# A change to a kernel

A Trainium2 kernel in Tile. Each change is traced through the code before it is run; then its result is given, and at the end why.

## The inputs

From the reference program:

~~~python
kernel_name = 'mk_hybrid_d2_jaxref_r8_632e92'
~~~

The reference program's inputs, by name, type and shape:

~~~text
L0_attn_a_X: float32 [2, 1024, 256]
L0_attn_a_Wq: float32 [256, 512]
L0_attn_a_Wk: float32 [256, 256]
L0_attn_a_Wv: float32 [256, 256]
L0_attn_a_Wo: float32 [512, 256]
L0_attn_b_Wq: float32 [256, 256]
L0_attn_b_Wk: float32 [256, 64]
L0_attn_b_Wv: float32 [256, 64]
L0_attn_b_Wproj: float32 [256, 256]
L0_ffn_W1: float32 [512, 256]
L0_ffn_b1: float32 [512]
L0_ffn_W2: float32 [512, 512]
L0_ffn_b2: float32 [512]
L0_ffn_W3: float32 [256, 512]
L0_ffn_b3: float32 [256]
L1_attn_a_Wq: float32 [256, 512]
L1_attn_a_Wk: float32 [256, 128]
L1_attn_a_Wv: float32 [256, 64]
L1_attn_a_Wo: float32 [256, 256]
L1_attn_a_lq1: float32 [16, 16]
L1_attn_a_lq2: float32 [16, 16]
L1_attn_a_lk1: float32 [16, 16]
L1_attn_a_lk2: float32 [16, 16]
L1_attn_a_rms_w: float32 [16]
L1_attn_b_Wq: float32 [256, 256]
L1_attn_b_Wk: float32 [256, 256]
L1_attn_b_Wv: float32 [256, 256]
L1_attn_b_Wo: float32 [256, 256]
L1_attn_b_Wbeta: float32 [256, 16]
L1_attn_b_ln_w: float32 [16, 16]
L1_attn_b_ln_b: float32 [16, 16]
L1_attn_b_Wg1: float32 [256, 16]
L1_attn_b_Wg2: float32 [16, 256]
L1_attn_b_norm_w: float32 [256]
L1_ffn_gate_W_packed: int32 [2048, 128]
L1_ffn_gate_scales: float32 [2048, 8]
L1_ffn_up_W_packed: int32 [2048, 128]
L1_ffn_up_scales: float32 [2048, 8]
L1_ffn_down_W_packed: int32 [256, 1024]
L1_ffn_down_scales: float32 [256, 64]
~~~

## The kernel

This version passes the check below. Parts that the changes do not touch are left out, as marked.

~~~python
import math
from contextlib import ExitStack
import numpy as np
import concourse.bass as bass
import concourse.tile as tile
from concourse import mybir
from concourse.masks import make_identity
F32 = mybir.dt.float32
I32 = mybir.dt.int32
BF16 = mybir.dt.bfloat16
AF = mybir.ActivationFunctionType
ALU = mybir.AluOpType
# ... lines 13 to 15 left out
B, T, C = 2, 1024, 256
NT = B * T
P = 128
NTT = NT // P
NB = T // P
# ... lines 21 to 30 left out
def interleave_into(out, a, b):
    interleave([lambda x=x: out.append(x) for x in a], [lambda x=x: out.append(x) for x in b])
class Net:
    def __init__(self, ctx, tc, ins):
        self.tc, self.nc, self.ins = tc, tc.nc, ins
        self._flip = 0
        self.const = ctx.enter_context(tc.tile_pool(name="const", bufs=1))
# ... lines 38 to 44 left out
    def make_constants(self):
        nc, const = self.nc, self.const
        self.ident = const.tile([P, P], F32, name="ident")
# ... lines 48 to 75 left out
    def load_w(self, pool, name, parts, engine=None):
        kc = parts[0].shape[0] // P
        n = sum(p.shape[1] for p in parts)
        w = pool.tile([P, kc, n], F32, name=name)
        at = 0
# ... lines 81 to 106 left out
    def layernorm_T(self, pool, work, psum, by_parity=False):
        nc = self.nc
        xT = pool.tile([P, 2, NT], F32, name="xnT")
        for b in range(B):
            st = work.tile([P, NB, 6], F32, tag="ln_st", name="ln_st")
            mv = work.tile([P, NB, 2], F32, tag="ln_mv", name="ln_mv")
# ... lines 113 to 118 left out
            for i in range(0, NB, 2):
                pt = psum.tile([P, 2, 2 * P], F32, tag="ln_t", name="ln_t")
                for j in range(2):
                    xn = work.tile([P, C], F32, tag="ln_xn", name="ln_xn")
# ... lines 123 to 126 left out
                    for kc in range(2):
                        src = xn[:, kc::2] if by_parity else xn[:, kc * P : (kc + 1) * P]
# ... lines 129 to 150 left out
    def layernorm_stats(self, work, tiles):
        nc = self.nc
        st = work.tile([P, B, 6], F32, tag="ln_st", name="ln_st")
        mv = work.tile([P, B, 2], F32, tag="ln_mv", name="ln_mv")
        for b, tt in enumerate(tiles):
            nc.vector.bn_stats(st[:, b, :], self.x[:, tt, :])
            nc.vector.bn_aggr(mv[:, b, :], st[:, b, :])
        mean = mv[:, :, 0]
        nc.gpsimd.tensor_scalar(mean, mean, -1.0, 1.0, ALU.mult, ALU.mult)
        return mv
    def layernorm_apply(self, work, tiles, mv, bufs=2):
        nc = self.nc
        rstd = self.rsqrt(work, mv[:, :, 1], 1.0, 1e-5, "ln")
        xn = work.tile([P, B, C], F32, tag="ln_xn", name="ln_xn", bufs=bufs)
        for b, tt in enumerate(tiles):
            nc.gpsimd.tensor_scalar(
                xn[:, b], self.x[:, tt, :], mv[:, b, 0:1], rstd[:, b : b + 1],
                ALU.add, ALU.mult,
            )
        return xn
    def layernorm_rows(self, work, tiles):
        return self.layernorm_apply(work, tiles, self.layernorm_stats(work, tiles))
    def layernorm_turn(self, work, pt, xn, by_parity, on_vector=False):
        nc = self.nc
        for b in range(B):
            for kc in range(2):
                src = xn[:, b, kc::2] if by_parity else xn[:, b, kc * P : (kc + 1) * P]
                nc.tensor.transpose(pt[:, kc, b * P : (b + 1) * P], src, self.ident)
        xT = work.tile([P, 2, B * P], F32, tag="xT", name="xT")
        if on_vector:
            nc.vector.tensor_scalar_mul(xT, pt, -1.0)
        else:
            nc.scalar.activation(xT, pt, AF.Copy, scale=-1.0)
        return xT
    def project(self, out, xT, tt, w, lo, hi):
        n = w.shape[1]
        for kc in range(n):
            self.nc.tensor.matmul(
                out, xT[:, kc, tt * P : (tt + 1) * P], w[:, kc, lo:hi],
                start=(kc == 0), stop=(kc == n - 1),
            )
    def add_projected(self, psum, work, y, i, tt, wo, bufs, bufs_t):
        nc = self.nc
        n = wo.shape[1]
        pt = psum.tile([P, 4, P], F32, tag="tp", name="yt_ps", bufs=bufs_t)
        for j in range(n):
            nc.tensor.transpose(pt[:, j, :], y[:, i, j * P : (j + 1) * P], self.ident)
        yT = work.tile([P, n, P], F32, tag="yT", name="yT")
        self.copy(yT, pt[:, 0:n, :])
        po = psum.tile([P, C], F32, tag="proj", name="po", bufs=bufs)
        for j in range(n):
            nc.tensor.matmul(po, yT[:, j, :], wo[:, j, :], start=(j == 0), stop=(j == n - 1))
        nc.vector.tensor_tensor(self.x[:, tt, :], self.x[:, tt, :], po, ALU.add)
    def rope(self, work, src, heads, d, cos, sin, halves, adds, tag, bufs=1):
# ... lines 205 to 207 left out
        s3 = src.rearrange("p (h d) -> p h d", d=d)
        nc.vector.tensor_tensor(
            t1, s3, cos.unsqueeze(1).to_broadcast([P, heads, d]), ALU.mult
        )
        for j in range(2):
            if halves:
                here = slice(j * d // 2, (j + 1) * d // 2)
                there = slice((1 - j) * d // 2, (2 - j) * d // 2)
            else:
                here, there = slice(j, d, 2), slice(1 - j, d, 2)
            nc.vector.tensor_tensor(
                t2[:, :, here], s3[:, :, there],
                sin[:, here].unsqueeze(1).to_broadcast([P, heads, d // 2]), ALU.mult,
            )
        for out, view in adds:
            nc.gpsimd.tensor_tensor(out, view(t1), view(t2), ALU.add)
# ... lines 224 to 229 stand in the diff
        for w in weights:
            at += w
            upto = round(len(pieces) * at / total)
            out.append(pieces[done:upto])
            done = upto
        return out
    def token_inputs(self, work, bank, tiles, made):
        def stats():
            made["mv"] = self.layernorm_stats(work, tiles)
        def rows():
            made["xn"] = self.layernorm_apply(work, tiles, made["mv"])
        def turn():
# ... lines 242 to 248 stand in the diff
            work = ctx.enter_context(tc.tile_pool(name="a_work", bufs=2))
            ps = ctx.enter_context(tc.tile_pool(name="a_ps", bufs=1, space=PSUM))
            ones = big.tile([P, 32], F32, name="ones")
            nc.gpsimd.memset(ones, 1.0)
            ctx.enter_context(self.in_order())
# ... lines 254 to 289 stand in the diff
        NH, NKV, HD = 16, 8, 32
# ... lines 291 to 305 stand in the diff
                            "p (s r) d -> p s r d", r=2)) for u in range(2)], "rq", 2)
        def keys(j, made):
# ... lines 308 to 330 stand in the diff
                nc.tensor.matmul(
                    po, shared["yT"][:, n, j * P : (j + 1) * P], wo[:, n, :],
                    start=(n == 0), stop=(n == 3),
                )
            xs = self.x[:, b * NB + 4 * c + j, :]
            nc.vector.tensor_tensor(xs, xs, po, ALU.add)
        def round_(u, r, kb):
            own = type("round", (), {})()
            q0 = max(512 * c, kb * P)
            m, off = 512 * (c + 1) - q0, q0 - 512 * c
            own.columns, own.last = m, kb == end
            def scores():
                pr = own.pr = work.tile([P, 4, 512], F32, tag="pr", name="pr", bufs=4)
                tiles = [
                    ps.tile([P, 2, 512], F32, tag="s", name="s", bufs=2) for _ in range(2)
                ]
# ... lines 347 to 353 stand in the diff
                for h in range(2):
                    nc.scalar.activation(
                        halves[h], tiles[h][:, :, 0:m], AF.Tanh, scale=1.0 / (16.0 * 50.0)
                    )
                for h in range(2):
                    nc.scalar.activation(halves[h], halves[h], AF.Exp, scale=50.0)
                    if kb >= 4 * c:
                        d = halves[h][:, :, 0:P]
                        nc.gpsimd.affine_select(
                            out=d, in_=d, compare_op=ALU.is_ge, fill=0.0, base=0,
                            pattern=[[0, 2], [1, P]], channel_multiplier=-1,
                        )
            def weigh():
                if kb == 0:
                    shared["py"] = ps.tile([P, 512], F32, tag="py", name="py")
                    shared["first"] = own.pr
# ... lines 370 to 376 stand in the diff
                    acc = shared["acc"] = work.tile(
                        [P, 4, 512], F32, tag="acc", name="acc", bufs=1
                    )
                    first = shared["first"]
                    nc.vector.tensor_tensor(
                        acc[:, :, off:512], first[:, :, off:512], pr[:, :, off:512], ALU.add
                    )
                    if off > 0:
                        nc.vector.tensor_copy(acc[:, :, 0:off], first[:, :, 0:off])
                elif kb > 1:
# ... lines 387 to 396 stand in the diff
                        start=True, stop=True,
                    )
                sums = work.tile([P, 16, 32], F32, tag="tns", name="turned", bufs=1)
                nc.vector.transpose(sums.rearrange("p n d -> p (n d)"), sm)
                rec = work.tile([P, 16], F32, tag="rec", name="rec")
                nc.vector.reciprocal(rec, sums[:, :, 0])
                nc.vector.tensor_tensor(
                    own.turned, own.turned, rec.unsqueeze(2).to_broadcast([P, 16, 32]), ALU.mult
                )
                nc.vector.transpose(
                    shared["yT"][:, 2 * u + r, :], own.turned.rearrange("p n d -> p (n d)")
                )
            own.scores, own.weigh, own.finish = scores, weigh, finish
            return own
        chunk = type("chunk", (), {})()
# ... lines 412 to 428 stand in the diff
        with ExitStack() as ctx:
            big = ctx.enter_context(tc.tile_pool(name="f_big", bufs=1))
            work = ctx.enter_context(tc.tile_pool(name="f_work", bufs=2))
            ps = ctx.enter_context(tc.tile_pool(name="f_ps", bufs=2, space=PSUM))
            xT = self.layernorm_T(big, work, ps)
            for c in range(4):
                cols = slice(c * 512, (c + 1) * 512)
                h1 = work.tile([P, 4, 512], F32, tag="h1", name="h1")
                h2 = work.tile([P, 4, 512], F32, tag="h2", name="h2")
                for src, at, n, w, bias, dst in (
                    (xT, cols, 2, w1, b1, h1), (h1, slice(0, 512), 4, w2, b2, h2),
                ):
                    for m in range(4):
                        ph = ps.tile([P, 512], F32, tag="ph", name="ph", bufs=3)
                        for kc in range(n):
                            nc.tensor.matmul(
                                ph, w[:, kc, m * P : (m + 1) * P], src[:, kc, at],
                                start=(kc == 0), stop=(kc == n - 1),
                            )
                        nc.scalar.activation(dst[:, m, :], ph, AF.Relu, bias=bias[:, m : m + 1])
                for j in range(4):
                    tt = 4 * c + j
                    po = ps.tile([P, C], F32, tag="po", name="po")
                    for kc in range(4):
                        nc.tensor.matmul(
                            po, h2[:, kc, j * P : (j + 1) * P], w3[:, kc, :],
                            start=(kc == 0), stop=(kc == 3),
                        )
                    xs = self.x[:, tt, :]
                    nc.vector.tensor_tensor(xs, xs, po, ALU.add)
                    nc.gpsimd.tensor_tensor(xs, xs, b3, ALU.add)
    def attn_b(self, w, wo, cos, sin):
        nc, tc = self.nc, self.tc
        lead = 10
        with ExitStack() as ctx:
            big = ctx.enter_context(tc.tile_pool(name="b_big", bufs=1))
            work = ctx.enter_context(tc.tile_pool(name="b_work", bufs=2))
            ps = ctx.enter_context(tc.tile_pool(name="b_ps", bufs=1, space=PSUM))
# ... lines 467 to 476 left out
            pools = (ps, big, work, w, wo, cos, sin, kpad, mask)
            chunks = []
            for b in range(B):
                kT = big.tile([P, T], F32, tag="kT", name="kT", bufs=2)
                v = big.tile([P, NB, 4, 32], F32, tag="v", name="v", bufs=2)
                nc.gpsimd.memset(v[:, :, :, 16:32], 1.0)
                chunks += [self.attn_b_chunk(pools, b, c, kT, v, qpad[c]) for c in range(2)]
            for step in chunks[0].inputs:
                step()
            quads, rounds, turns, fill = [], [], {}, {}
            def add(n, step):
                fill.setdefault(n, []).append(step)
            for n, chunk in enumerate(chunks):
                at = len(quads)
                size = len(chunk.quads)
                inputs = chunks[n + 1].inputs if n + 1 < len(chunks) else []
# ... lines 493 to 501 left out
            for n in range(max(fill) + 1):
                pieces = fill.get(n, [])
                here, last = (
# ... lines 505 to 519 left out
    def attn_b_chunk(self, pools, b, c, kT, v, qk):
        nc = self.nc
        ps, big, work, w, wo, cos, sin, kpad, mask = pools
        HD = 16
# ... lines 524 to 527 left out
        bank = psum
# ... lines 529 to 550 left out
        def turn_keys(j):
            i = 4 * c + j
            pt = bank("kt_ps")[:, 0:P]
            nc.tensor.transpose(pt, kpad[i % 2], self.ident)
            nc.scalar.copy(kT[:, i * P : (i + 1) * P], pt)
        def turn_queries(j):
            pt = bank("qt_ps").rearrange("p (t q) -> p t q", q=P)
            for t in range(4):
                nc.tensor.transpose(pt[:, t, :], qk[:, j, t], self.ident)
            nc.scalar.copy(shared["qT"][:, :, j * P : (j + 1) * P], pt)
        def highest(t, j, lo):
            i = 4 * c + j
            n = min(512, (i + 1) * P - lo)
            tiles = [psum("s1") for _ in range(4)]
            for g in range(4):
                rows = slice(32 * g, 32 * g + 32)
# ... lines 567 to 580 left out
        def turn(t):
            if c == 1:
                m = qk[:, :, t, :, HD]
                nc.vector.tensor_tensor(m, m, shared["nm2"][:, t], ALU.min)
            pt = bank("qm_ps").rearrange("p (j q) -> p j q", q=P)
            for j in range(4):
                nc.tensor.transpose(pt[:, j, :], qk[:, j, t], self.ident)
            qm = shared["qm"][t] = work.tile([P, 512], F32, tag="qmT", name="qmT", bufs=3)
            nc.scalar.copy(qm.rearrange("p (j q) -> p j q", q=P), pt)
        def round_(t, kb):
            own = type("round", (), {})()
            q0 = max(512 * c, kb * P)
            m, off = 512 * (c + 1) - q0, q0 - 512 * c
            def scores():
                pr = own.pr = work.tile([P, 4, 512], F32, tag="pr", name="pr", bufs=4)
                tiles = [psum("s2") for _ in range(4)]
                for g in range(4):
                    rows = slice(32 * g, 32 * g + 32)
# ... lines 599 to 610 left out
            def weigh():
                if kb == 0:
                    shared["py"] = ps.tile([P, 512], F32, tag="py", name="py")
                py = shared["py"]
                for g in range(4):
                    nc.tensor.matmul(
                        py[32 * g : 32 * g + 32, off:512], v[:, kb, g, :], own.pr[:, g, off:512],
                        start=(kb == 0), stop=(kb == end),
                    )
                if kb == end:
                    self.divide_by_sums(work, py, shared["yT"], t)
            own.scores, own.weigh = scores, weigh
            return own
        def output(j):
            po = bank("po")[:, 0:C]
            for u in range(2):
                nc.tensor.matmul(
                    po, shared["yT"][:, u, j * P : (j + 1) * P], wo[:, u, :],
                    start=(u == 0), stop=(u == 1),
                )
            xs = self.x[:, b * NB + 4 * c + j, :]
            nc.vector.tensor_tensor(xs, xs, po, ALU.add)
        chunk = type("chunk", (), {})()
        chunk.quads = [
            lambda t=t, j=j, lo=lo: highest(t, j, lo)
            for t in range(4) for j in range(4) for lo in range(0, (4 * c + j + 1) * P, 512)
        ]
        chunk.turns = [lambda t=t: turn(t) for t in range(4)]
        chunk.rounds = [round_(t, kb) for t in range(4) for kb in range(end + 1)]
        chunk.outputs = [lambda j=j: output(j) for j in range(4)]
        chunk.inputs = []
        for p in range(2):
            made = {}
# ... lines 644 to 651 left out
    def divide_by_sums(self, work, py, yT, t):
        nc = self.nc
        turned = work.tile([P, 16, 32], F32, tag="turned", name="turned")
# ... lines 655 to 659 left out
        at = 16 * (t % 2)
# ... lines 661 to 685 left out
    def attn_d_ffn1(self, w, wo, cos, sin, nlam, rms_w, deq):
        nc, tc = self.nc, self.tc
        NH, NKV, D = 16, 4, 16
        with ExitStack() as ctx:
            big = ctx.enter_context(tc.tile_pool(name="d_big", bufs=1))
            work = ctx.enter_context(tc.tile_pool(name="d_work", bufs=2))
            ps = ctx.enter_context(tc.tile_pool(name="d_ps", bufs=1, space=PSUM))
            self.ps = tc.alloc_tile_pool(name="d_ps0", bufs=1, space=PSUM)
# ... lines 694 to 711 left out
            kT = [big.tile([P, 2, T], F32, name=f"kT{b}") for b in range(B)]
# ... lines 713 to 716 left out
            at, pairs = {}, []
            def add(n, *steps):
                at.setdefault(max(n, -1), []).extend(steps)
            for i in range(NB):
# ... lines 721 to 734 left out
                stats, rows, turn, gate, gelu, up, down = self.ffn1_parts(ps, work, i, deq)
# ... lines 736 to 751 left out
            for n in range(max(at) + 1):
                if n == 16 * 4:
                    self.ps.release()
                    self.ps = tc.alloc_tile_pool(name="d_ps1", bufs=1, space=PSUM)
                    self.small = False
                fill = at.get(n, [])
                k = (len(fill) + 2) // 3, (2 * len(fill) + 2) // 3
                u, last, turned, weighed = (pair(n - j) for j in range(4))
# ... lines 760 to 780 left out
    def bank(self, ps, name):
        if self.small:
            self._flip ^= 1
            if self._flip:
                return self.ps.tile([P, 512], F32, tag="g", name=name)
        return ps.tile([P, 512], F32, tag="g", name=name)
    def attn_d_inputs(self, ps, work, tile_, i):
        def stats():
            tile_.mv = self.layernorm_stats(work, (i, NB + i))
        def rows():
            tile_.xn = self.layernorm_apply(work, (i, NB + i), tile_.mv, 1)
        def turn():
            pt = self.bank(ps, "ln_t").rearrange("p (k t) -> p k t", k=2)
            tile_.xT = self.layernorm_turn(work, pt, tile_.xn, False)
        return stats, rows, turn
    def attn_d_block(self, pools, tile_, b, qb, kT, v):
        nc = self.nc
        ps, work, w, cos, sin, half, nlam, neg_row = pools
        NH, NKV, D = 16, 4, 16
        nk = (qb + 1) * P
        here = slice(qb * P, nk)
        large = qb >= 4
        made, shared = {}, {}
        def bank(name):
            return self.bank(ps, name)
# ... lines 806 to 813 left out
        def queries():
            pq = bank("pq")
            self.project(pq, tile_.xT, b, w, 0, 512)
            qr = made["qr"] = work.tile([P, 4, NKV + 2, 32], F32, tag="qr", name="qr", bufs=1)
            roped(qr, pq, NH, lambda t: t.rearrange("p (g t) d -> p t g d", t=4))
        def keys():
            pkv = bank("pkv")
            self.project(pkv[:, 0:192], tile_.xT, b, w, 512, 704)
            kr = made["kr"] = work.tile([P, NKV + 2, 32], F32, tag="kr", name="kr", bufs=1)
            roped(kr, pkv[:, 0:128], NKV, lambda t: t)
            nc.scalar.copy(
                v[:, qb, :, 0:D], pkv[:, 128:192].rearrange("p (g d) -> p g d", d=D)
            )
        def turn_queries(a):
            if a == 0:
                made["q"] = work.tile([P, 2, 4, P], F32, tag="qT", name="qT")
            pt = bank("t_ps").rearrange("p (n q) -> p n q", q=P)
            for t in range(4):
                nc.tensor.transpose(pt[:, t, :], made["qr"][:, t, 2 * a : 2 * a + 4], self.ident)
            nc.scalar.activation(made["q"][:, a], pt, AF.Copy, scale=0.25)
        def turn_keys():
            pt = bank("t_ps").rearrange("p (n q) -> p n q", q=P)
            for a in range(2):
                nc.tensor.transpose(pt[:, a, :], made["kr"][:, 2 * a : 2 * a + 4], self.ident)
            for a in range(2):
                nc.vector.tensor_scalar_mul(kT[:, a, here], pt[:, a, :], half[:, a : a + 1])
# ... lines 840 to 922 left out
            def turn(h):
                dT = self.ps.tile(
                    [P, 512 if self.small else 1024], F32, tag="dT", name="dT"
                ).rearrange("p (n q) -> p n q", q=P)
                for kb in range(qb + 1):
                    nc.tensor.transpose(
                        dT[:, kb, :], own.p[h][0][:, kb * P : (kb + 1) * P], self.ident
                    )
                pT = work.tile([P, NB, P], F32, tag="pT", name="pT", bufs=4)
                nc.scalar.activation(pT[:, 0 : qb + 1, :], dT[:, 0 : qb + 1, :], AF.Exp)
                shared[t, s + h] = pT
# ... lines 934 to 936 left out
        def weigh(t):
            if t == 0:
                shared["py"] = ps.tile([P, 4, P], F32, tag="py", name="py")
            py = shared["py"]
            for kb in range(qb + 1):
                for g in range(4):
                    nc.tensor.matmul(
                        py[32 * g : 32 * g + 32, t, :], v[:, kb, g, :], shared[t, g][:, kb, :],
                        start=(kb == 0), stop=(kb == qb),
                    )
            if t == 3:
                if b == 0:
                    tile_.turned = work.tile(
                        [P, B, 4, 4, 32], F32, tag="turned", name="turned", bufs=1
                    )
                nc.vector.transpose(
                    tile_.turned[:, b].rearrange("p t n d -> p (t n d)"),
                    py.rearrange("p t q -> p (t q)"),
                )
# ... lines 956 to 1039 left out
        def stats():
            f.mv = self.layernorm_stats(work, (i, NB + i))
        def rows():
            f.xn = self.layernorm_apply(work, (i, NB + i), f.mv, 1)
        def turn():
            pt = self.bank(ps, "ln_t").rearrange("p (k t) -> p k t", k=2)
            f.xT = self.layernorm_turn(work, pt, f.xn, True)
            f.inter = work.tile([P, 16, B * P], F32, tag="inter", name="inter", bufs=1)
        def hidden(m2, w):
            ph = self.bank(ps, "ph").rearrange("p (j t) -> p j t", j=2)
            for j in range(2):
                m = 2 * m2 + j
                for kc in range(2):
                    nc.tensor.matmul(
                        ph[:, j, :], w[:, kc, m * P : (m + 1) * P], f.xT[:, kc, :],
                        start=(kc == 0), stop=(kc == 1),
                    )
            out = f.inter[:, 2 * m2 : 2 * m2 + 2, :]
            if w is wg:
                nc.scalar.copy(out, ph)
            else:
                nc.vector.tensor_tensor(out, out, ph, ALU.mult)
# ... lines 1062 to 1080 left out
    def ttt_ffn1(self, w, deq):
        nc, tc = self.nc, self.tc
        D = 16
        with ExitStack() as ctx:
            big = ctx.enter_context(tc.tile_pool(name="t_big", bufs=1))
            work = ctx.enter_context(tc.tile_pool(name="t_work", bufs=2))
            ps = ctx.enter_context(tc.tile_pool(name="t_ps", bufs=1, space=PSUM))
# ... lines 1088 to 1113 left out
            t.w2 = big.tile([P, 4, D], F32, name="w2")
# ... lines 1115 to 1140 left out
            for i in range(NB):
# ... lines 1142 to 1180 left out
                outputs = self.ttt_outputs(i, data, qh)
                last_ffn, ffn = ffn, self.ffn1_tile(i, deq)
# ... lines 1183 to 1185 left out
    def ttt_product(self, out, lhs, rhs, first, start_all=False):
# ... lines 1187 to 1193 left out
    def ttt_inputs(self, i):
        nc, t = self.nc, self.t
        big, work, ps, dram = t.pools
        w = t.w
        D = 16
# ... lines 1199 to 1203 left out
        def turn():
            pt = gen("ln_t").rearrange("p (k t) -> p k t", k=2)
            t_.xT = self.layernorm_turn(work, pt, t_.xn, False)
# ... lines 1207 to 1222 left out
        def keys():
# ... lines 1224 to 1297 left out
        def weights(pairs):
            ag, kq = t_.ag, t_.kq
            for pair in pairs:
# ... lines 1301 to 1308 left out
                at = slice(2 * pair, 2 * pair + 2)
# ... lines 1310 to 1342 left out
            own = work.tile([P, 2, B, 8, 16], F32, tag="own", name="own", bufs=1)
# ... lines 1344 to 1364 left out
    def ttt_step(self, n, data, last):
        nc, t = self.nc, self.t
        work, ps = t.pools[1:3]
        D = 16
        def tile_(name, shape=(P, 4, D), bufs=2):
# ... lines 1370 to 1379 left out
        sq, sm = tile_("k_sq"), tile_("var", (P, 4))
# ... lines 1381 to 1399 left out
    def ttt_outputs(self, i, data, qh):
        nc, t = self.nc, self.t
        big, work, ps, dram = t.pools
        D = 16
# ... lines 1404 to 1406 left out
        def normalize():
# ... lines 1408 to 1411 left out
            src = qh_d.rearrange("(h c) n b e -> n b c h e", c=16)
# ... lines 1413 to 1418 left out
            for step in range(2):
# ... lines 1420 to 1426 left out
                if step == 0:
# ... lines 1428 to 1432 left out
        def turn():
            pt = ps.tile([P, 2, B * P], F32, tag="gen", name="o_t", bufs=2)
            for b in range(B):
                for kc in range(2):
                    nc.tensor.transpose(
                        pt[:, kc, b * P : (b + 1) * P], o[:, b, kc * P : (kc + 1) * P], self.ident
                    )
            data.oT = work.tile([P, 2, B * P], F32, tag="xT", name="oT")
            nc.scalar.copy(data.oT, pt)
        def project():
            po = ps.tile([P, B, C], F32, tag="gen", name="po", bufs=2)
            for b in range(B):
                self.project(po[:, b], data.oT, b, t.w["wo"], 0, C)
                xs = self.x[:, b * NB + i, :]
                nc.vector.tensor_tensor(xs, xs, po[:, b], ALU.add)
        return [normalize, turn, project]
    def ffn1_tile(self, i, deq):
        nc, t = self.nc, self.t
        big, work, ps, dram = t.pools
        wg, wu, wd = deq
        f = type("ffn", (), {})()
        inter = []
        def rows():
            f.xn = self.layernorm_rows(work, (i, NB + i))
        def turn():
            pt = ps.tile([P, 2, B * P], F32, tag="gen", name="ln_t", bufs=2)
            f.xT = self.layernorm_turn(work, pt, f.xn, True)
        def hidden(m2):
            pg, pu = (ps.tile([P, 2, 256], F32, tag="g", name=n, bufs=2) for n in ("pg", "pu"))
            for ph, m_ in ((pg, wg), (pu, wu)):
                for j in range(2):
                    m = 2 * m2 + j
                    for kc in range(2):
                        nc.tensor.matmul(
                            ph[:, j, :], m_[:, kc, m * P : (m + 1) * P], f.xT[:, kc, :],
                            start=(kc == 0), stop=(kc == 1),
                        )
            out = work.tile([P, 2, 256], F32, tag="inter", name="inter", bufs=9)
            nc.scalar.activation(out, pg, AF.Gelu_apprx_tanh)
            nc.vector.tensor_tensor(out, out, pu, ALU.mult)
            inter.append(out)
        def down(b, half):
            if b == half == 0:
                f.po = ps.tile([P, B, C], F32, tag="po", name="po")
            for m in range(8 * half, 8 * half + 8):
                nc.tensor.matmul(
                    f.po[:, b], inter[m // 2][:, m % 2, b * P : (b + 1) * P],
                    wd[:, m % 2, (m // 2) * C : (m // 2 + 1) * C],
                    start=(m == 0), stop=(m == 15),
                )
            if half == 1:
                xs = self.x[:, b * NB + i, :]
                nc.vector.tensor_tensor(xs, xs, f.po[:, b], ALU.add)
# ... lines 1486 to 1493 stand in the diff
        net.load_x(ins["L0_attn_a_X"])
        net.make_constants()
        nlam = net.diff_lambda(ins)
        todo = STAGES[first:last]
        wd_ = tc.alloc_tile_pool(name="wd", bufs=1)
        p = "L1_attn_a_"
        wd = net.load_w(wd_, "wd", [ins[p + k] for k in ("Wq", "Wk", "Wv")])
        wdo = net.load_w(wd_, "wdo", [ins[p + "Wo_ugtd"]])
        rms_w = wd_.tile([P, 1], F32, name="rms_w")
        nc.scalar.dma_start(rms_w, ins[p + "rms_w"])
        rope_d = net.load_rope(wd_, "rope_d", 32)
        with tc.tile_pool(name="w0", bufs=1) as w0:
            rope_a = net.load_rope(w0, "rope_a", 32)
            rope_b = net.load_rope(w0, "rope_b", 16)
            p = "L0_attn_a_"
            wa = net.load_w(w0, "wa", [ins[p + k] for k in ("Wq", "Wk", "Wv")])
            wao = net.load_w(w0, "wao", [ins["L0_attn_a_Wo_urs"]])
            p = "L0_ffn_"
            w1, w2, w3 = (net.load_w(w0, f"w{i}", [ins[f"{p}W{i}T"]]) for i in (1, 2, 3))
            b1, b2 = (w0.tile([P, 4], F32, name=f"b{i}") for i in (1, 2))
            for i, t in ((1, b1), (2, b2)):
                nc.scalar.dma_start(t, ins[f"{p}b{i}"])
            b3 = net.load_row(w0, "b3", ins[p + "b3"])
            p = "L0_attn_b_"
            wb = net.load_w(w0, "wb", [ins[p + k] for k in ("Wq", "Wk", "Wv")])
# ... lines 1519 to 1525 stand in the diff
                    net.attn_b(wb, wbo, *rope_b)
            if {"attn_d", "ttt"} & set(todo):
                w4 = ctx.enter_context(tc.tile_pool(name="w4", bufs=1, side="right"))
                deq = [
                    net.dequantize(w4, k, ins[f"L1_ffn_{k}_packed"], ins[f"L1_ffn_{k}_scales"])
                    for k in ("gate", "up", "down")
                ]
        if "attn_d" in todo:
            net.attn_d_ffn1(wd, wdo, *rope_d, nlam, rms_w, deq)
        wd_.release()
        if "ttt" in todo:
            w1_ = ctx.enter_context(tc.tile_pool(name="w1", bufs=1))
            p = "L1_attn_b_"
            tw = {
                "wqkv": net.load_w(w1_, "wt", [ins[p + k] for k in ("Wq", "Wk", "Wv")]),
                "wo": net.load_w(w1_, "wto", [ins[p + "Wo"]]),
                "wbeta": net.load_w(w1_, "wbeta", [ins[p + "Wbeta"]]),
                "wg1": net.load_w(w1_, "wg1", [ins[p + "Wg1"]]),
                "ln_w": net.load_row(w1_, "ln_w", ins[p + "ln_w"]),
                "ln_b": net.load_row(w1_, "ln_b", ins[p + "ln_b"]),
            }
            for k, shape in (
                ("Wg2", [16, C]), ("norm_w", [P, 2]), ("ln_w_hc", [P, 2, 16])
            ):
                tw[k.lower()] = w1_.tile(shape, F32, name=k.lower())
                nc.scalar.dma_start(tw[k.lower()], ins[p + k])
            net.ttt_ffn1(tw, deq)
        o = out.rearrange("b (i p) c -> p (b i) c", p=P)
        for j in range(4):
            nc.sync.dma_start(o[:, 4 * j : 4 * j + 4, :], net.x[:, 4 * j : 4 * j + 4, :])
def _rope_tables(d, halves):
    f = np.float32
    inv = f(1.0) / np.power(f(10000.0), np.arange(0, d, 2, dtype=f) / f(d))
    ang = (np.arange(T, dtype=f)[:, None] * inv[None, :]).astype(np.float64)
    cos, sin = np.cos(ang), np.sin(ang)
    if halves:
        c, s = np.concatenate([cos, cos], 1), np.concatenate([-sin, sin], 1)
    else:
        c, s = np.stack([cos, cos], 2).reshape(T, d), np.stack([-sin, sin], 2).reshape(T, d)
    both = np.stack([c, s]).astype(f).reshape(2, NB, P, d)
    return np.ascontiguousarray(both.transpose(2, 0, 1, 3))
def arrange(inputs):
    a = {k: np.asarray(v) for k, v in inputs.items()}
# ... lines 1569 to 1575 left out
    for i in (1, 2, 3):
        out[f"L0_ffn_W{i}T"] = a[f"L0_ffn_W{i}"].T
    for i in (1, 2):
        out[f"L0_ffn_b{i}"] = a[f"L0_ffn_b{i}"].reshape(4, P).T
# ... lines 1580 to 1583 left out
    for k in ("Wq", "Wk", "Wv", "Wg2", "Wo", "ln_w", "ln_b", "norm_w"):
# ... lines 1585 to 1587 left out
        else:
            lead = () if k in ("ln_w", "ln_b", "norm_w") else t.shape[:1]
            t = t.reshape(*lead, 2, 8, 16).swapaxes(-3, -2).reshape(*lead, C)
        out[f"L1_attn_b_{k}"] = t
    out["L1_attn_b_norm_w"] = out["L1_attn_b_norm_w"].reshape(2, P).T
    for k in ("gate", "up"):
        for part in ("W_packed", "scales"):
            t = a[f"L1_ffn_{k}_{part}"].T
            t = t.reshape(-1, 8, P, 2).transpose(0, 1, 3, 2).reshape(-1, 2048)
            out[f"L1_ffn_{k}_{part.replace('W_', '')}"] = t
    t = a["L1_ffn_down_W_packed"].T.reshape(8, P, C).transpose(1, 0, 2)
    out["L1_ffn_down_packed"] = t.reshape(P, 2048)
    t = a["L1_ffn_down_scales"].T.reshape(8, 8, C).transpose(1, 0, 2)
    out["L1_ffn_down_scales"] = t.reshape(8, 2048)
    out["rope_a"] = _rope_tables(32, True)
# ... lines 1603 to 1609 stand in the diff
        k: nc.dram_tensor(f"in_{k}", v.shape, mybir.dt.from_np(v.dtype), kind="ExternalInput").ap()
        for k, v in arrays.items()
    }
    out = nc.dram_tensor("out", (B, T, C), F32, kind="ExternalOutput").ap()
    with tile.TileContext(nc) as tc:
        build(tc, ins, out, first, last)
    return nc
def kernel(**inputs):
    from concourse.bass_utils import run_bass_kernel_spmd
    arrays = arrange(inputs)
    nc = program(arrays)
    r = run_bass_kernel_spmd(nc, [{f"in_{k}": v for k, v in arrays.items()}], core_ids=[0])
    return r.results[0]["out"]
~~~

## The check

Each version is built for the chip and then run in the instruction-level simulator with its race detector on. The run must end, and the outputs must be finite and agree with the reference within bounds. A version can fail by a data race, a semaphore race, a deadlock, NaN or inf, wrong values, a read of memory that it has not written, or a refusal by the build. The simulator fills memory that was never written with NaN and refuses most reads of bytes that still belong to an earlier tile. Tile gives a tile its slot at its first write; tiles of one tag take their slots in the order in which the code first writes them, while other ready work may be reordered; a deadlock over slots is found when the kernel is built. The race detector takes semaphore waits and drains, with what follows from them, as order. Queue order serves between TensorE's matmuls and transposes, except in the row-tile case below; on another engine it does not order a compute instruction's write after an earlier compute instruction's read, whatever the distance. It also counts as data races, when nothing orders them, two engines on one PSUM bank and 32-partition quadrant, reads included; two matmuls from different row tiles of one tiling mode into one bank and quadrant; and two Pool instructions in which different Q7 cores both read or both write the same 16 partitions, the cores being counted from each operand's start partition. A wait on an engine's compute instruction covers its earlier compute instructions. Most reads of SBUF or PSUM bytes last written under another tensor's name are refused, padding included.

## Change 1, to the kernel above

~~~diff
--- before.py
+++ after.py
@@ -224,6 +224,21 @@
     def in_order(self):
         ET = mybir.EngineType
         return self.tc.manual_schedule(engines={ET.PE, ET.DVE, ET.Activation, ET.Pool})
+    def share(self, weights, pieces):
+        total, cost = sum(weights), sum(c for c, _ in pieces)
+        out, at, done, spent = [], 0.0, 0, 0.0
+        for n, w in enumerate(weights):
+            at += w
+            here = []
+            while done < len(pieces) and (
+                n == len(weights) - 1
+                or spent + pieces[done][0] / 2 <= cost * at / total
+            ):
+                spent += pieces[done][0]
+                here.append(pieces[done][1])
+                done += 1
+            out.append(here)
+        return out
     def spread(self, weights, pieces):
         total, at, out = sum(weights), 0.0, []
         done = 0
@@ -242,7 +257,7 @@
             pt = bank("ln_t").rearrange("p (k t) -> p k t", k=2)
             made["xT"] = self.layernorm_turn(work, pt, made["xn"], False, True)
         return [stats, rows, turn]
-    def attn_a(self, w, wo, cos, sin):
+    def attn_a_ffn0(self, w, wo, cos, sin, ffn):
         nc, tc = self.nc, self.tc
         with ExitStack() as ctx:
             big = ctx.enter_context(tc.tile_pool(name="a_big", bufs=1))
@@ -254,36 +269,113 @@
             pools = (ps, big, work, w, wo, cos, sin, ones)
             chunks = []
             for b in range(B):
-                kT = big.tile([P, 2, T], F32, tag="kT", name="kT", bufs=2)
-                v = big.tile([P, NB, 8, 32], F32, tag="v", name="v", bufs=2)
+                kT, v = {}, {}
                 chunks += [self.attn_a_chunk(pools, b, c, kT, v) for c in range(2)]
-            for step in chunks[0].inputs:
+            def bank(name):
+                return ps.tile([P, 512], F32, tag="g", name=name, bufs=3)
+            after = [self.ffn0_pieces(work, bank, 4 * n, *ffn) for n in range(4)]
+            for _, step in chunks[0].inputs:
                 step()
+            def mixed(a, b):
+                out = []
+                interleave_into(out, a, b)
+                return out
+            held = 9
             rounds, fill = [], []
-            for n, chunk in enumerate(chunks):
-                inputs = chunks[n + 1].inputs if n + 1 < len(chunks) else []
-                outs = chunks[n - 1].outputs if n else []
-                pieces = []
-                interleave_into(pieces, inputs, [lambda: None] * 2 + outs if outs else [])
-                fill += self.spread([r.columns for r in chunk.rounds], pieces)
+            for chunk, first, second, third in (
+                (chunks[0], chunks[1].inputs, [], []),
+                (chunks[1], chunks[2].inputs, chunks[0].outputs + after[0], []),
+                (chunks[2], chunks[3].inputs, chunks[1].outputs, []),
+                (chunks[3], after[1], chunks[2].outputs + after[2][:6], after[2][6:-held]),
+            ):
+                weights = [r.columns + 100 for r in chunk.rounds]
+                quota = sum(weights[:3]) / sum(weights) * sum(
+                    cost for cost, _ in first + second + third
+                )
+                n = 0
+                while n < len(first) and quota > 0:
+                    quota -= first[n][0]
+                    n += 1
+                fill += self.share(weights[:3], first[:n])
+                fill += self.share(weights[3:], mixed(first[n:], second) + third)
                 rounds += chunk.rounds
-            for n in range(len(rounds) + 2):
-                here, last, ended = (
-                    rounds[n - j] if 0 <= n - j < len(rounds) else None for j in range(3)
+            for n in range(len(rounds) + 3):
+                here, turned, ended = (
+                    rounds[n - j] if 0 <= n - j < len(rounds) else None for j in (0, 2, 3)
                 )
                 pieces = fill[n] if n < len(fill) else []
                 if here:
                     here.scores()
                 for piece in pieces[:1]:
                     piece()
-                if last:
-                    last.weigh()
+                if turned:
+                    turned.weigh()
                 if ended and ended.last:
                     ended.finish()
                 for piece in pieces[1:]:
                     piece()
-            for step in chunks[-1].outputs:
+            rest = mixed(after[2][-held:], chunks[3].outputs + after[3][:6]) + after[3][6:]
+            for _, step in rest:
                 step()
+    def ffn0_pieces(self, work, bank, i, w1, w2, w3, b1, b2, b3):
+        nc = self.nc
+        f = type("ffn", (), {})()
+        def stats(p):
+            f.mv = self.layernorm_stats(work, (i + 2 * p, i + 2 * p + 1))
+        def rows(p):
+            tiles = (i + 2 * p, i + 2 * p + 1)
+            f.xn = self.layernorm_apply(work, tiles, f.mv)
+            for tt in tiles:
+                xs = self.x[:, tt, :]
+                nc.gpsimd.tensor_tensor(xs, xs, b3, ALU.add)
+        def turn(p):
+            if p == 0:
+                f.xT = work.tile([P, 2, 512], F32, tag="fx", name="fxT", bufs=1)
+            pt = bank("ln_t").rearrange("p (k t) -> p k t", k=2)
+            for j in range(2):
+                for kc in range(2):
+                    nc.tensor.transpose(
+                        pt[:, kc, j * P : (j + 1) * P], f.xn[:, j, kc * P : (kc + 1) * P],
+                        self.ident,
+                    )
+            nc.vector.tensor_scalar_mul(f.xT[:, :, 2 * p * P : 2 * (p + 1) * P], pt, -1.0)
+        def hidden(m, part, src, w, bias, dst):
+            n = w.shape[1]
+            if part == 0:
+                f.ph = bank("ph")
+                if m == 0:
+                    h = work.tile([P, 4, 512], F32, tag=dst, name=dst, bufs=1)
+                    setattr(f, dst, h)
+            for kc in range(2 * part, 2 * part + 2):
+                nc.tensor.matmul(
+                    f.ph, w[:, kc, m * P : (m + 1) * P], getattr(f, src)[:, kc],
+                    start=(kc == 0), stop=(kc == n - 1),
+                )
+            if 2 * part + 2 == n:
+                nc.vector.tensor_scalar(
+                    getattr(f, dst)[:, m, :], f.ph, bias[:, m : m + 1], 0.0, ALU.add, ALU.max
+                )
+        def output(j):
+            po = bank("po")[:, 0:C]
+            for kc in range(4):
+                nc.tensor.matmul(
+                    po, f.h2[:, kc, j * P : (j + 1) * P], w3[:, kc, :],
+                    start=(kc == 0), stop=(kc == 3),
+                )
+            xs = self.x[:, i + j, :]
+            nc.vector.tensor_tensor(xs, xs, po, ALU.add)
+        out = []
+        for p in range(2):
+            out += [(0.8, lambda p=p, s=s: s(p)) for s in (stats, rows, turn)]
+        for m in range(4):
+            out.append((1.75, lambda m=m: hidden(m, 0, "xT", w1, b1, "h1")))
+        for m in range(4):
+            for part in range(2):
+                out.append(
+                    (1.75, lambda m=m, part=part: hidden(m, part, "h1", w2, b2, "h2"))
+                )
+        out += [(1.75, lambda j=j: output(j)) for j in range(4)]
+        return out
     def attn_a_chunk(self, pools, b, c, kT, v):
         nc = self.nc
         ps, big, work, w, wo, cos, sin, ones = pools
@@ -291,15 +383,17 @@
         shared, roped = {}, {}
         end = 4 * c + 3
         def bank(name):
-            return ps.tile([P, 512], F32, tag="g", name=name, bufs=2)
+            return ps.tile([P, 512], F32, tag="g", name=name, bufs=3)
         def queries(j, made):
             if j == 0:
                 shared["qT"] = big.tile([P, 2, 2, 512], F32, tag="qT", name="qT", bufs=2)
+                kT[c] = big.tile([P, 2, 512], F32, tag="kT", name="kT", bufs=3)
+                v[c] = big.tile([P, 4, 8, 32], F32, tag="v", name="v", bufs=3)
                 shared["yT"] = big.tile([P, 4, 512], F32, tag="yT", name="yT", bufs=2)
             i = 4 * c + j
             pq = bank("pq")
             self.project(pq, made["xT"], j % 2, w, 0, 512)
-            qr = roped["q"] = work.tile([P, 2, 2, 4, HD], F32, tag="qr", name="qr")
+            qr = roped["q", j] = work.tile([P, 2, 2, 4, HD], F32, tag="qr", name="qr")
             self.rope(work, pq, NH, HD, cos[:, i, :], sin[:, i, :], True,
                       [(qr[:, u].rearrange("p r s d -> p s r d"),
                         lambda t, u=u: t[:, 8 * u : 8 * u + 8, :].rearrange(
@@ -308,23 +402,22 @@
             i = 4 * c + j
             pkv = bank("pkv")
             self.project(pkv, made["xT"], j % 2, w, 512, 1024)
-            kr = roped["k"] = work.tile([P, NKV, HD], F32, tag="kr", name="kr")
+            kr = roped["k", j] = work.tile([P, NKV, HD], F32, tag="kr", name="kr")
             self.rope(work, pkv[:, 0:256], NKV, HD, cos[:, i, :], sin[:, i, :], True,
                       [(kr, lambda t: t)], "rq", 2)
-            nc.vector.tensor_copy(v[:, i], pkv[:, 256:512].rearrange("p (h d) -> p h d", d=HD))
+            nc.vector.tensor_copy(v[c][:, j], pkv[:, 256:512].rearrange("p (h d) -> p h d", d=HD))
         def turn_queries(j):
             pt = bank("t_ps").rearrange("p (n q) -> p n q", q=P)
             for n in range(4):
-                nc.tensor.transpose(pt[:, n, :], roped["q"][:, n // 2, n % 2], self.ident)
+                nc.tensor.transpose(pt[:, n, :], roped["q", j][:, n // 2, n % 2], self.ident)
             nc.vector.tensor_copy(
                 shared["qT"].rearrange("p u r t -> p (u r) t")[:, :, j * P : (j + 1) * P], pt
             )
         def turn_keys(j):
-            i = 4 * c + j
             pt = bank("t_ps").rearrange("p (n q) -> p n q", q=P)
             for u in range(2):
-                nc.tensor.transpose(pt[:, u, :], roped["k"][:, 4 * u : 4 * u + 4, :], self.ident)
-            nc.vector.tensor_copy(kT[:, :, i * P : (i + 1) * P], pt[:, 0:2])
+                nc.tensor.transpose(pt[:, u, :], roped["k", j][:, 4 * u : 4 * u + 4, :], self.ident)
+            nc.vector.tensor_copy(kT[c][:, :, j * P : (j + 1) * P], pt[:, 0:2])
         def output(j):
             po = bank("po")[:, 0:C]
             for n in range(4):
@@ -347,7 +440,7 @@
                 for s in range(4):
                     rows = slice(32 * s, 32 * s + 32)
                     nc.tensor.matmul(
-                        tiles[s // 2][:, s % 2, 0:m], kT[rows, u, kb * P : (kb + 1) * P],
+                        tiles[s // 2][:, s % 2, 0:m], kT[kb // 4][rows, u, kb % 4 * P : (kb % 4 + 1) * P],
                         shared["qT"][rows, u, r, off:512], start=True, stop=True,
                     )
                 halves = [pr[:, 2 * h : 2 * h + 2, off:512] for h in range(2)]
@@ -370,7 +463,7 @@
                 py, pr = shared["py"], own.pr
                 for s in range(4):
                     nc.tensor.matmul(
-                        py[32 * s : 32 * s + 32, off:512], v[:, kb, 4 * u + s, :],
+                        py[32 * s : 32 * s + 32, off:512], v[kb // 4][:, kb % 4, 4 * u + s, :],
                         pr[:, s, off:512], start=(kb == 0), stop=(kb == end),
                     )
                 if kb == 1:
@@ -387,10 +480,10 @@
                     acc = shared["acc"][:, :, off:512]
                     nc.vector.tensor_tensor(acc, acc, pr[:, :, off:512], ALU.add)
                 if kb == end:
-                    own.turned = work.tile([P, 16, 32], F32, tag="tny", name="turned")
+                    own.turned = work.tile([P, 16, 32], F32, tag="tny", name="turned", bufs=1)
                     nc.vector.transpose(own.turned.rearrange("p n d -> p (n d)"), py)
             def finish():
-                sm = ps.tile([P, 512], F32, tag="sm", name="sm")
+                sm = bank("sm")
                 for s in range(4):
                     nc.tensor.matmul(
                         sm[32 * s : 32 * s + 32, :], ones, shared["acc"][:, s, :],
@@ -412,17 +505,21 @@
         chunk.rounds = [
             round_(u, r, kb) for u in range(2) for r in range(2) for kb in range(end + 1)
         ]
-        chunk.outputs = [lambda j=j: output(j) for j in range(4)]
+        chunk.outputs = [(1.75, lambda j=j: output(j)) for j in range(4)]
         chunk.inputs = []
         for p in range(2):
             made = {}
             i = b * NB + 4 * c + 2 * p
-            chunk.inputs += self.token_inputs(work, bank, (i, i + 1), made)
-            for j in (2 * p, 2 * p + 1):
-                chunk.inputs += [
-                    lambda j=j, m=made: queries(j, m), lambda j=j, m=made: keys(j, m),
-                    lambda j=j: turn_queries(j), lambda j=j: turn_keys(j),
-                ]
+            chunk.inputs += [
+                (0.8, step) for step in self.token_inputs(work, bank, (i, i + 1), made)
+            ]
+            j = 2 * p
+            for cost, f, *args in (
+                (1.75, queries, j, made), (1.75, keys, j, made), (1.75, queries, j + 1, made),
+                (0.6, turn_queries, j), (1.75, keys, j + 1, made), (0.35, turn_keys, j),
+                (0.6, turn_queries, j + 1), (0.35, turn_keys, j + 1),
+            ):
+                chunk.inputs.append((cost, lambda f=f, args=args: f(*args)))
         return chunk
     def ffn0(self, w1, w2, w3, b1, b2, b3):
         nc, tc = self.nc, self.tc
@@ -1486,8 +1583,8 @@
         return [rows, turn] + [lambda m=m: hidden(m) for m in range(8)] + [
             lambda b=b, h=h: down(b, h) for b in range(B) for h in range(2)
         ]
-STAGES = ["attn_a", "ffn0", "attn_b", "ffn0", "attn_d", "ttt"]
-def build(tc, ins, out, first=0, last=6):
+STAGES = ["attn_a", "attn_b", "ffn0", "attn_d", "ttt"]
+def build(tc, ins, out, first=0, last=5):
     nc = tc.nc
     with ExitStack() as ctx:
         net = Net(ctx, tc, ins)
@@ -1519,7 +1616,7 @@
             wbo = net.load_w(w0, "wbo", [ins["L0_attn_b_Wproj_ugtd"]])
             for s in todo:
                 if s == "attn_a":
-                    net.attn_a(wa, wao, *rope_a)
+                    net.attn_a_ffn0(wa, wao, *rope_a, (w1, w2, w3, b1, b2, b3))
                 elif s == "ffn0":
                     net.ffn0(w1, w2, w3, b1, b2, b3)
                 elif s == "attn_b":
@@ -1603,7 +1700,7 @@
     out["rope_b"] = _rope_tables(16, True)
     out["rope_d"] = _rope_tables(32, False)
     return {k: np.ascontiguousarray(v) for k, v in out.items()}
-def program(arrays, first=0, last=6):
+def program(arrays, first=0, last=5):
     import concourse.bacc as bacc
     nc = bacc.Bacc("TRN2", target_bir_lowering=False, num_devices=1)
     ins = {
~~~

### Trace

1. Hunks in order.
- `share` added: cost-weighted split of (cost, step) pairs.
- `attn_a` becomes `attn_a_ffn0`. `kT, v` become dicts, `bank` has 3 buffers, `after` holds FFN pieces, the fill tables change, and `weigh` lags by 2 and `finish` by 3.
- `ffn0_pieces` added: tags `fx`, `h1`, `h2` (bufs=1), bank `g`, `self.x`.
- Chunk: `g` 2→3; `kT`, `v` per chunk, bufs=3; `roped` keyed by j; `kb // 4` indexing; `tny` bufs=1; `sm` moves into `g`; inputs reordered.
- STAGES has five entries, `last=5`, and the call site passes the FFN weights.

2. PSUM banks. `s` is [P,2,512] fp32, two banks, bufs=2: 4. `py` 1, `g` 3. The `sm` tag is gone, since `sm = bank("sm")`. The total is 8 of 8, as before (2+4+1+1). It fits.

3. `share`. The last weight takes everything left (`n == len(weights) - 1`), so no piece is lost. `fill` gets 3 + (len-3) entries per chunk, aligned with `rounds`. With `second=[]`, `mixed` calls `interleave_into` with an empty list, a call the old loop also made for its first chunk. Each tuple passes through `out.append(x)` intact, and `share` strips the cost.

4. Does a `finish` come before its outputs? Chunk 0 has 16 rounds; round 15 finishes at n=18. Chunk 1's first three fills (16, 17, 18) hold only `first[:n]`; `chunks[0].outputs` can start at 19. yT is therefore complete. The same three-slot shift holds for chunks 2 and 3, and the loop runs to `len(rounds) + 3`, so the last finish (at len+2) precedes `rest`.

5. `pr` has bufs=4 with the longer lag. At n, `scores` takes pr(n) before `weigh(n-2)`. Live are n, n-1, n-2, and n-3 if that was kb=0, because `shared["first"]` is read at kb=1, which is exactly `weigh(n-2)`. That makes 4 of 4. pr(n-4) had its last use at iteration n-1 at the latest. No cycle.

6. `acc` (bufs=1): a group ending at round m has `finish` at m+3, and the next kb=1 weigh is at m+4. `tny` with bufs=1 is written at m+2 and last read at m+3; the next is four or more rounds later. `py` is read by the transpose at m+2 and rewritten at m+3. `finish` does not use `shared["py"]`, so its replacement at m+3 is harmless.

7. `kT`/`v`, bufs=3. During chunk 1, (b0,c0), (b0,c1) and (b1,c0) are live. The fourth is filled in chunk 2, possibly at iteration m+1, where m is chunk 1's last round. Could `keys(0)` then wait on a `weigh` issued later? It needs the b0,c0 slot; v[0] is last read at kb=3, round m-4, weighed at m-2. kT[0] is last read in `scores(m-4)`. Closed by `v[kb // 4]`. `qT` (2): chunk 3's copy follows chunk 1's last scores. `yT` (2): chunk 2's first finish follows chunk 0's outputs, which chunk 1's fill completes.
Columns: kb=7 reads kT[1], columns 384:512, written by `turn_keys(3)`. Each chunk's inputs finish within the preceding chunk's fill.

8. `roped`: the order q0,k0,q1,tq0,k1,tk0,tq1,tk1 keeps two qr and two kr live, with bufs=2 for each. The keys `("q", j)` stop j=1 from replacing j=0. `project` uses j % 2 with j = 2p or 2p+1, matching the tile pair.

9. `g` held across pieces: `f.ph` spans part 0 and part 1 of w2. In chunk 1, costs total 22.6+39.8=62.4; the first three weights are 1836/16512, quota 6.94, so n=6. Then 16 inputs mix with 26 others, about one foreign piece between the parts, plus perhaps one `sm`: three banks at most. At the end, `after[2][:-9]` stops at index 12, which is m=1 part 0, with part 1 opening the `rest` list. Between them comes the last `sm`: two. The `interleave` body is left out; with 9 against 10 items an even merge is expected. Foreign tiles release by themselves, so the held bank starves nobody.

10. `fx`, `h1`, `h2` have bufs=1 while two FFNs overlap in chunk 3. Quota: (32.8+11.8+12.25)*0.1112=6.3, so n=7, leaving 15 of `after[1]` against 10. `after[2]`'s `turn(0)` is item 6 of the 10, alongside about item 9 of the 15. The last reader of the old `fxT` is `after[1][9]`, item 2. Its readers precede the new write. `h1` of `after[2]` is in `third`, after all of `after[1]`. In `rest`, `after[3][6:]` follows everything.
`ln_mv` and `ln_xn`: at most one live per list, two lists, bufs=2.

11. FFN arithmetic. `rows` applies the norm and only then adds b3 to `xs`; `stats` read x earlier, and these accesses go through tiles tracked by Tile. xT is negated as in `layernorm_turn`. w1: n=2, part 0 runs kc 0,1 with start and stop, then bias and max 0, a ReLU. w2: start at kc=0, stop at kc=3 over two parts, in a bank nobody else holds, so the Trainium skill's PSUM warning about a second `first_mm` clearing bits is not met. VectorE reads one PSUM input with an SBUF pointer and writes SBUF: legal. Tiles `i = 4 * n` match b*8+4c. The outputs of chunk n precede `after[n]`, so x is final before its norm.

12. Row tiles: the four K=32 score matmuls go to separate banks (`tiles[s // 2][:, s % 2]`). The `sm` matmuls are K=128, in distinct quadrants. No collision arises there.

13. SBUF, bytes. Growth: fx 4096 + h1 8192 + h2 8192 - tny 2048 - kT 4096 - v 4096 = 10240. Work: pr 32768, acc 8192, tns 2048, tny 2048, qr 4096, kr 2048, rq about 8192, xT 4096, ln_xn 4096, fx/h1/h2 20480, rec 128: 88192. Big: 12288+12288+16384+16384+128=57472. w0 about 37920; wd about 9760; x and ident 16896. The sum is 210240 against the roughly 208 KiB (212992) that the Trainium skill's SBUF page gives, 2752 left. Small statistics tiles and the unseen constants must fit in that; the constants' lines are left out, as are rope's tiles. Tight, but no printed line exceeds it.

14. Stages: the old list ran attn_a, ffn0, attn_b, ffn0; the new one merges the first two, and slice 0:5 covers all. The arithmetic is preserved.

15. Weighing: no ordering or value fault appears. The riskiest access is the reuse of the single `fxT` slot by `after[2]`, closed by the order in `mixed(first[n:], second) + third`. The remaining doubt is SBUF space, then a slot cycle on `g`. The forecast is a pass.

Verdict before the run: it passes the check (chance of passing: 78 in 100).

### Result

The version passed the check. It also gave the right result on a Trainium2 chip.

## Why change 1 passed

A near version read memory that it had not written, or went out of bounds:

~~~text
RuntimeError: Attempt to read data for sbuf tensor yT_992 (id: 177) accessed memory that's potentially conflicting with
  - yT_205 (line 385, 
~~~

From that version to this one:

~~~diff
--- before.py
+++ after.py
@@ -281,15 +281,22 @@
                 interleave_into(out, a, b)
                 return out
-            none = [(1.0, lambda: None)] * 3
             held = 9
-            beside = [
-                chunks[1].inputs,
-                mixed(chunks[2].inputs, none + chunks[0].outputs + after[0]),
-                mixed(chunks[3].inputs, none + chunks[1].outputs),
-                none + mixed(chunks[2].outputs + after[2][:6], after[1]) + after[2][6:-held],
-            ]
             rounds, fill = [], []
-            for chunk, pieces in zip(chunks, beside):
-                fill += self.share([r.columns + 100 for r in chunk.rounds], pieces)
+            for chunk, first, second, third in (
+                (chunks[0], chunks[1].inputs, [], []),
+                (chunks[1], chunks[2].inputs, chunks[0].outputs + after[0], []),
+                (chunks[2], chunks[3].inputs, chunks[1].outputs, []),
+                (chunks[3], after[1], chunks[2].outputs + after[2][:6], after[2][6:-held]),
+            ):
+                weights = [r.columns + 100 for r in chunk.rounds]
+                quota = sum(weights[:3]) / sum(weights) * sum(
+                    cost for cost, _ in first + second + third
+                )
+                n = 0
+                while n < len(first) and quota > 0:
+                    quota -= first[n][0]
+                    n += 1
+                fill += self.share(weights[:3], first[:n])
+                fill += self.share(weights[3:], mixed(first[n:], second) + third)
                 rounds += chunk.rounds
             for n in range(len(rounds) + 3):
~~~

The place most easily broken is the hand-over of `yT` between chunks. `output(j)` reads all four `yT` planes, and the last plane is written only by the last round's `finish`. `rounds[n - j]` with j=3 runs that `finish` in the next chunk's third round. An output placed in the first two fills, or as the third fill's first piece, reads too early.

This version closes the gap by position. `fill += self.share(weights[:3], first[:n])` gives those three fills only pieces of `first`, and outputs enter through `weights[3:]`.

The near version relied on cost. `none` was three empty pieces of 1.0. In its last list the total is 59.85, and each of the first three weights is 612 of 16512, so the running limits are 2.22, 4.44 and 6.65. Two empties fit the first fill and the third starts the second. If the unseen `interleave` puts `output(0)` next, its midpoint 3.875 fits the second fill, before `finish`. One or two `after[1]` pieces ahead would still make it the third fill's first piece.

The message fits: `yT_992` was read while its bytes still belonged to `yT_205`. With `bufs=2` the pair is likely chunk 2's tile and chunk 0's. The rule comes from the message and the check. The near version on a chip: not run.

The trace in hindsight. Step 4 decided it: round 15 finishes at n=18, fills 16 to 18 hold only `first[:n]`, and outputs start at 19. That is the guard whose absence broke the near version.

Recounted and equal: quota 6.94 with n=6, quota 6.3 with n=7, `after[2]` cut after index 12, growth 10240, sum 210240, 2752 left.

Step 15 ranked the single `fxT` slot as riskiest; the near run shows the `yT` hand-over was at least as exposed, though step 4 had closed it. Steps 9 and 10 rested on the left-out `interleave` body, and step 13 on left-out tiles and "about 8192" for rope. The result settles those doubts for this build: space sufficed and no slot cycle arose on `g`.

To carry over. When a software pipeline's lag grows and filler work is spread by cost, check by iteration number that each reader is placed after the delayed writer. Count the position inside the iteration too, since empty pieces with a cost do not guarantee whole iterations of delay.
